# A change to a kernel

A Trainium2 kernel in raw Bass. Each change is traced through the code before it is run; then its result is given, and at the end why.

## The inputs

From the reference program:

~~~python
kernel_name = 'mk_cond_resid_d1_seqx_r2_8d1098'
_drawn_inputs = setup_inputs
def setup_inputs(seed: int=0):
    np.random.seed(seed)
    _w = jnp.asarray
    def _rec_inputs():
        import jax
        import jax.numpy as jnp
        _rk = jax.random.key(seed)
        x = -0.0003929 + 0.9999 * jax.random.normal(jax.random.fold_in(_rk, 1), (64, 128, 2048), jnp.float32)
        _lenS = 128 - jax.random.randint(jax.random.fold_in(_rk, 7), (64,), 0, max(1, 128 // 4) + 1, jnp.int32)
        _lenS2 = 128 - jax.random.randint(jax.random.fold_in(_rk, 8), (64,), 0, max(1, 128 // 4) + 1, jnp.int32)
        itok_B_8_3872 = jax.random.randint(jax.random.fold_in(_rk, 11), (64,), 8, 3873, jnp.int32)
        return (x, itok_B_8_3872)
    x, itok_B_8_3872 = _rec_inputs()
    def _L0_cond_setup():
        import math
        import jax, jax.numpy as jnp
        import numpy as np
        H, N, B, L = (128, 64, 16, 2048)
        DT_MIN, DT_MAX = (0.001, 0.1)
        def _get_kernel(log_dt, C, log_A_real, A_imag, length):
            Cc = C[..., 0] + 1j * C[..., 1]
            dt = jnp.exp(log_dt)
            A = -jnp.exp(log_A_real) + 1j * A_imag
            dtA = A * dt[:, None]
            P = dtA[:, :, None] * jnp.arange(length, dtype=jnp.float32)
            Cs = Cc * (jnp.exp(dtA) - 1.0) / A
            K = 2.0 * jnp.einsum('hn,hnl->hl', Cs, jnp.exp(P)).real
            return K
        key = jax.random.key(seed)
        ks = jax.random.split(key, 6)
        u = jax.random.normal(ks[0], (B, H, L), dtype=jnp.float32)
        length = jax.random.randint(ks[1], (B,), 0, L)
        log_dt = jax.random.uniform(ks[2], (H,), dtype=jnp.float32) * (math.log(DT_MAX) - math.log(DT_MIN)) + math.log(DT_MIN)
        C = jax.random.normal(ks[3], (H, N, 2), dtype=jnp.float32)
        log_A_real = jnp.log(0.5 * jnp.ones((H, N), dtype=jnp.float32))
        A_imag = math.pi * jnp.broadcast_to(jnp.arange(N, dtype=jnp.float32), (H, N))
        D = jax.random.normal(ks[4], (H,), dtype=jnp.float32)
        return {'u': u, 'length': length, 'log_dt': log_dt, 'C': C, 'log_A_real': log_A_real, 'A_imag': A_imag, 'D': D}
    _L0_cond_all = _L0_cond_setup()
    _L0_cond_in = {k: v for k, v in _L0_cond_all.items() if k in ('log_dt', 'C', 'log_A_real', 'A_imag', 'D')}
    del _L0_cond_all
    return {'x': x, 'itok_B_8_3872': itok_B_8_3872, 'L0_cond_log_dt': _L0_cond_in['log_dt'], 'L0_cond_C': _L0_cond_in['C'], 'L0_cond_log_A_real': _L0_cond_in['log_A_real'], 'L0_cond_A_imag': _L0_cond_in['A_imag'], 'L0_cond_D': _L0_cond_in['D']}
def setup_inputs(seed=0):
    import zlib
    import numpy as np
    out = dict(_drawn_inputs(seed))
    spreads = {'L0_cond_log_A_real': (-0.6931471824645996, 0.2)}
    factors = {}
    for name, (base, spread) in spreads.items():
        noise = np.random.default_rng([zlib.crc32(name.encode()), seed]).standard_normal(out[name].shape)
        drawn = base * np.exp(spread * noise) if base else spread * noise
        out[name] = jnp.asarray(drawn.astype(out[name].dtype))
    for name, factor in factors.items():
        out[name] = (out[name] * factor).astype(out[name].dtype)
    return out
~~~

## The kernel

This version passes the check below. Lines that stand in the diff are not repeated here, as marked.

~~~python
import math
from contextlib import ExitStack
import concourse.bass as bass
from concourse import mybir
ALU = mybir.AluOpType
ACT = mybir.ActivationFunctionType
F32 = mybir.dt.float32
F32R = mybir.dt.float32r
I32 = mybir.dt.int32
B, H, L, N = 64, 128, 2048, 64
P = 128
BLK = 128
CHUNK = 2 * BLK
HALF = L // 2
# ... lines 15 to 21 stand in the diff
POWERS = [2 ** k for k in range(11)]
NPOW = len(POWERS)
ZCOLS = [(1, 7), (2, 6), (3, 5), (5, 8)]
HOPS = [(1, 7, 1), (1, 6, 2), (0, 4, 4)]
S_X1, S_X2, S_Y1, S_Y2, S_R = 16, 17, 18, 19, 20
NSPEC = 26
def s4d_kernel(nc, x, length, log_dt, C, log_A_real, A_imag, D, out):
    ctx = ExitStack()
    with ctx:
        def sb(name, shape, dt=F32):
            return ctx.enter_context(nc.sbuf_tensor(name, shape, dt))
        def sem(name):
            return ctx.enter_context(nc.semaphore(name))
        krows = nc.dram_tensor("krows", [H, KROW], F32)
        prm = sb("prm", [P, 1 + N])
        cin = sb("cin", [P, 2 * N])
        aim = sb("aim", [P, N])
        drow = sb("drow", [1, H])
        ilen = sb("ilen", [P, 1], I32)
        flen = sb("flen", [P, 1])
        ex0 = sb("ex0", [P, 1 + N])
        wide = sb("wide", [P, 3 * NPOW * N])
        em1 = sb("em1", [P, N])
        cs = sb("cs", [P, 8, N])
        nat = sb("nat", [P, NSPEC, P])
        spec = sb("spec", [P, NSPEC, H])
        ident = sb("ident", [P, P])
# ... lines 49 to 56 stand in the diff
        q4 = sb("q4", [P, H * 8])
        RV = sb("RV", [P, H, 12])
        bsel = sb("bsel", [P, H, SQ])
        onei = sb("onei", [1, 8, SQ])
# ... lines 61 to 74 stand in the diff
        pf = [sb(f"pf{i}", [P, 2, CHUNK]) for i in range(2)]
        fhi = [sb(f"fhi{i}", [P, CHUNK], F32R) for i in range(2)]
        flo = [sb(f"flo{i}", [P, CHUNK], F32R) for i in range(2)]
        traw = [sb(f"traw{i}", [P, CHUNK]) for i in range(2)]
        thi = [sb(f"thi{i}", [P, CHUNK], F32R) for i in range(2)]
        tlo = [sb(f"tlo{i}", [P, CHUNK], F32R) for i in range(2)]
        npn = NPOW * N
# ... lines 82 to 88 stand in the diff
        ti = wide[:, 2 * npn:3 * npn].bitcast(I32)
        dexp = wide[0:1, 0:H * SQ].rearrange("p (h i) -> p h i", i=SQ)
        ksb = nat[:, 0:SQ, :]
        def bank(name):
            return ctx.enter_context(nc.psum_tensor(name, [P, 512], F32))
        xt = [bank("xt_even"), bank("xt_odd")]
        vb = bank("vb")
        tab = bank("tab")
        yb = [[bank(f"y{i}{k}") for k in range(2)] for i in range(2)]
        pro = [xt[0], xt[1], vb, tab, yb[0][0], yb[0][1], yb[1][0]]
        s_prm = sem("s_prm")
        s_len = sem("s_len")
        s_pool0 = sem("s_pool0")
        s_dve = sem("s_dve")
# ... lines 103 to 112 stand in the diff
        s_gpa = sem("s_gpa")
        s_kz = sem("s_kz")
        s_kd = sem("s_kd")
        s_x = [sem(f"s_x{i}") for i in range(SLOTS)]
        s_out = [sem(f"s_out{i}") for i in range(SLOTS)]
        s_t = [sem(f"s_t{i}") for i in range(2)]
        s_tr = sem("s_tr")
        s_et = sem("s_et")
        s_in = sem("s_in")
# ... lines 122 to 130 stand in the diff
        s_elo = sem("s_elo")
        s_fhi = sem("s_fhi")
        s_flo = sem("s_flo")
        s_thi = sem("s_thi")
        s_tlo = sem("s_tlo")
        s_pred = sem("s_pred")
        s_pf = sem("s_pf")
        s_r = sem("s_r")
        x_v = x.rearrange("b h (m f t) -> h f b m t", f=2, t=CHUNK)
        o_v = out.rearrange("b h (m f t) -> h f b m t", f=2, t=CHUNK)
        def groups(eng, body):
            for j in range(SLOTS):
                body(0, j)
# ... lines 144 to 168 stand in the diff
                link(eng.tensor_tensor(b, t2[:, part, :, old], s, ALU.mult))
                link(eng.tensor_tensor(t1[:, part, :, new], a, b, ALU.subtract))
                eng.tensor_tensor(a, t2[:, part, :, old], c, ALU.mult)
                link(eng.tensor_tensor(b, t1[:, part, :, old], s, ALU.mult))
                link(eng.tensor_tensor(t2[:, part, :, new], a, b, ALU.add))
                m *= 2
        block = ctx.enter_context(nc.Block())
        @block.sync
        def _(sp):
            sp.dma_start(prm[:, 0:1], log_dt.rearrange("(h a) -> h a", a=1)).then_inc(s_prm, 16)
            sp.dma_start(prm[:, 1:1 + N], log_A_real).then_inc(s_prm, 16)
            sp.dma_start(cin[:], C.rearrange("h n c -> h (n c)")).then_inc(s_prm, 16)
            sp.dma_start(aim[:], A_imag).then_inc(s_prm, 16)
            sp.dma_start(drow[:], D.rearrange("(a h) -> a h", a=1)).then_inc(s_prm, 16)
            for f in range(2):
# ... lines 184 to 198 stand in the diff
            sp.wait_ge(s_ksb, 4)
            for c in range(8):
                dst = bass.AP(krows.ap().tensor, c * KROW, [[SQ, SQ], [8 * KROW, SQ], [1, SQ]])
                sp.dma_start(dst, ksb[c * SQ:(c + 1) * SQ, :, c * SQ:(c + 1) * SQ]).then_inc(s_kd, 16)
            sp.wait_ge(s_kz, 16)
# ... lines 204 to 227 stand in the diff
            def link(ins):
                done[0] += 1
                ins.then_inc(s_gp, 1)
                pool.wait_ge(s_gp, done[0])
            link(pool.memset(zpad[:], 0.0))
            link(pool.memset(ident[:], 0.0))
            link(pool.affine_select(out=ident[:], in_=ident[:], compare_op=ALU.not_equal, fill=1.0, base=0,
                                    pattern=[[-1, P]], channel_multiplier=1))
            link(pool.tensor_tensor(dmask[:], ident[:, 0:N], ident[:, N:2 * N], ALU.add))
            link(pool.memset(onei[:], 0.0))
# ... lines 238 to 329 stand in the diff
            def link(ins):
                done[0] += 1
                ins.then_inc(s_dve, 1)
                dve.wait_ge(s_dve, done[0])
            LOG2E = 1.0 / math.log(2.0)
            LN2A = 0.693359375
            LN2B = math.log(2.0) - LN2A
            ROUND = 1.5 * 2.0 ** 23
            def exp(dst, src, n, minus1=None):
                k, r, q, i = ta[:, 0:n], tb[:, 0:n], tc_[:, 0:n], ti[:, 0:n]
                link(dve.tensor_scalar(r, src, -87.0, 87.0, ALU.max, ALU.min))
                link(dve.tensor_scalar(k, r, LOG2E, ROUND, ALU.mult, ALU.add))
                link(dve.tensor_scalar(k, k, ROUND, None, ALU.subtract))
                link(dve.scalar_tensor_tensor(out=r, in0=k, scalar=-LN2A, in1=r, op0=ALU.mult, op1=ALU.add))
                link(dve.scalar_tensor_tensor(out=r, in0=k, scalar=-LN2B, in1=r, op0=ALU.mult, op1=ALU.add))
                dve.tensor_scalar(i, k, 127.0, float(2 ** 23), ALU.add, ALU.mult)
                link(dve.tensor_scalar(q, r, 1.0 / math.factorial(7), None, ALU.mult))
                for d in range(6, 0, -1):
                    link(dve.scalar_tensor_tensor(out=q, in0=q, scalar=1.0 / math.factorial(d), in1=r,
                                                  op0=ALU.add, op1=ALU.mult))
                two_k = i.bitcast(F32)
                link(dve.scalar_tensor_tensor(out=dst, in0=q, scalar=1.0, in1=two_k, op0=ALU.add, op1=ALU.mult))
                if minus1 is not None:
                    m = minus1.shape[1]
                    link(dve.tensor_tensor(q[:, 0:m], q[:, 0:m], two_k[:, 0:m], ALU.mult))
                    link(dve.scalar_tensor_tensor(out=minus1, in0=two_k[:, 0:m], scalar=-1.0, in1=q[:, 0:m],
                                                  op0=ALU.add, op1=ALU.add))
            dve.wait_ge(s_prm, 16 * 5)
            exp(ex0[:], prm[:], 1 + N)
            dt = ex0[:, 0:1]
            link(dve.tensor_scalar(arg[:, 0, :], ex0[:, 1:1 + N], dt, -1.0, ALU.mult, ALU.mult))
            link(dve.tensor_scalar(ang[:, 0, :], aim[:], dt, None, ALU.mult))
            for k in range(1, NPOW):
                dve.tensor_scalar(arg[:, k, :], arg[:, 0, :], float(POWERS[k]), None, ALU.mult)
                ins = dve.tensor_scalar(ang[:, k, :], ang[:, 0, :], float(POWERS[k]), None, ALU.mult)
            link(ins)
            c1 = 6.28125
            c2 = round((2 * math.pi - c1) * 2 ** 21) / 2 ** 21
            c3 = 2 * math.pi - c1 - c2
            flat = ang.rearrange("p k n -> p (k n)")
            link(dve.tensor_scalar(ta, flat, 1.0 / (2 * math.pi), ROUND, ALU.mult, ALU.add))
            link(dve.tensor_scalar(ta, ta, ROUND, None, ALU.subtract))
            for c in (c1, c2, c3):
                link(dve.scalar_tensor_tensor(out=flat, in0=ta, scalar=-c, in1=flat, op0=ALU.mult, op1=ALU.add))
            link(dve.tensor_scalar(flat, flat, 3.1415925, -3.1415925, ALU.min, ALU.max))
            dve.tensor_copy(cs[:, 0, 0:1], ex0[:, 0:1]).then_inc(s_ang, 1)
            exp(mag.rearrange("p k n -> p (k n)"), arg.rearrange("p k n -> p (k n)"), NPOW * N, em1[:])
            dve.wait_ge(s_sin, 1)
            m, s, f = (t.rearrange("p k n -> p (k n)") for t in (mag, sh, sn))
# ... lines 379 to 385 stand in the diff
            l1i = lim[:, 0, :]
            dve.tensor_tensor(dn, ar, ar, ALU.mult)
            link(dve.tensor_tensor(t1, ai, ai, ALU.mult))
            link(dve.tensor_tensor(dn, dn, t1, ALU.add))
            link(dve.reciprocal(dn, dn))
            dve.tensor_tensor(n1, l1i, ai, ALU.mult)
            link(dve.tensor_tensor(t1, l1r, ar, ALU.mult))
            link(dve.tensor_tensor(n1, n1, t1, ALU.subtract))
            dve.tensor_tensor(n2, l1r, ai, ALU.mult)
            link(dve.tensor_tensor(t1, l1i, ar, ALU.mult))
            link(dve.scalar_tensor_tensor(out=n2, in0=n2, scalar=-1.0, in1=t1, op0=ALU.mult, op1=ALU.subtract))
            link(dve.tensor_tensor(n1, n1, dn, ALU.mult))
            link(dve.tensor_tensor(n2, n2, dn, ALU.mult))
            c_re = cin[:].rearrange("p (n c) -> p c n", c=2)[:, 0, :]
            c_im = cin[:].rearrange("p (n c) -> p c n", c=2)[:, 1, :]
            dve.tensor_tensor(cr, c_re, n1, ALU.mult)
            link(dve.tensor_tensor(t1, c_im, n2, ALU.mult))
            link(dve.tensor_tensor(cr, cr, t1, ALU.subtract))
            dve.tensor_tensor(ci, c_re, n2, ALU.mult)
            link(dve.tensor_tensor(t1, c_im, n1, ALU.mult))
            link(dve.tensor_tensor(ci, ci, t1, ALU.add))
# ... lines 407 to 415 stand in the diff
            put(S_X2, im, lre[:, 0, :], -1.0)
            put(S_Y1, re, cr, 2.0)
            put(S_Y1, im, ci, -2.0)
            put(S_Y2, re, ci, 2.0)
            put(S_Y2, im, cr, 2.0)
            for q in range(3):
                put(S_R + 2 * q, re, lre[:, 8 + q, :])
                put(S_R + 2 * q, im, lim[:, 8 + q, :], -1.0)
                put(S_R + 2 * q + 1, re, lim[:, 8 + q, :])
                ins = put(S_R + 2 * q + 1, im, lre[:, 8 + q, :])
            ins.then_inc(s_nat, 1)
            dve.wait_ge(s_len, 32)
            link(dve.tensor_copy(flen[:], ilen[:]))
            dve.wait_ge(s_pool0, 1)
            link(dve.tensor_scalar(mask[:], mask[:], flen[:, 0:1], None, ALU.is_lt))
            for k in range(2):
# ... lines 432 to 507 stand in the diff
                mm = pe.matmul(o, onei[:].rearrange("p c i -> p (c i)"),
# ... lines 509 to 587 stand in the diff
    import concourse.bacc as _bacc
    from concourse import mybir as _mybir
    from concourse.bass_utils import run_bass_kernel_spmd as _run
    nc = _bacc.Bacc("TRN2", target_bir_lowering=False, num_devices=1)
    arrays, args = {}, []
    for name in _INS:
        a = _np.ascontiguousarray(inputs[name])
        arrays[f"in_{name}_dram"] = a
        args.append(nc.dram_tensor(f"in_{name}_dram", a.shape, _mybir.dt.from_np(a.dtype), kind="ExternalInput").ap())
    out = nc.dram_tensor("out_0_dram", inputs["x"].shape, _mybir.dt.float32, kind="ExternalOutput").ap()
    s4d_kernel(nc, *args, out)
    r = _run(nc, [arrays], core_ids=[0])
    return r.results[0]["out_0_dram"]
~~~

## The check

Each version is built for the chip and then run in the instruction-level simulator with its race detector on. The run must end, and the outputs must be finite and agree with the reference within bounds. A version can fail by a data race, a semaphore race, a deadlock, NaN or inf, wrong values, a read of memory that it has not written, or a refusal by the build. The simulator fills memory that was never written with NaN and refuses most reads of bytes that still belong to an earlier tile.

## Change 1, to the kernel above

~~~diff
--- before.py
+++ after.py
@@ -15,7 +15,7 @@
 CPH = HALF // CHUNK
 NC = 2 * CPH
 SQ = 16
-SLOTS = 4
+SLOTS = 6
 GROUPS = H // SLOTS
 KROW = 384
 PAD = BLK - 1
@@ -49,8 +49,8 @@
         dmask = sb("dmask", [P, N])
         W1 = sb("W1", [P, 2, H, SQ])
         W2 = sb("W2", [P, 2, H, SQ])
-        B1 = sb("B1", [P, 2, H, SQ])
-        B2 = sb("B2", [P, 2, H, SQ])
+        B1 = sb("B1", [P, 1, H, SQ])
+        B2 = sb("B2", [P, 1, H, SQ])
         q1 = sb("q1", [P, H * 8])
         q2 = sb("q2", [P, H * 8])
         q3 = sb("q3", [P, H * 8])
@@ -61,14 +61,13 @@
         zpad = sb("zpad", [P, PAD + 2])
         mask = sb("mask", [P, HALF], I32)
         xs = [sb(f"xs{i}", [P, HALF]) for i in range(SLOTS)]
-        uhi = [sb(f"uhi{i}", [P, NC * B], F32R) for i in range(2)]
-        ulo = [sb(f"ulo{i}", [P, NC * B], F32R) for i in range(2)]
+        uhi = [[sb(f"uhi{i}{p}", [P, NC * B], F32R) for p in range(2)] for i in range(2)]
+        ulo = [[sb(f"ulo{i}{p}", [P, NC * B], F32R) for p in range(2)] for i in range(2)]
         uod = [sb(f"uod{i}", [P, NC * B]) for i in range(2)]
         zhi = [sb(f"zhi{i}", [P, NC * B], F32R) for i in range(2)]
         zlo = [sb(f"zlo{i}", [P, NC * B], F32R) for i in range(2)]
-        ehi = [sb(f"ehi{i}", [P, P], F32R) for i in range(2)]
-        elo = [sb(f"elo{i}", [P, P], F32R) for i in range(2)]
-        eod = [sb(f"eod{i}", [P, P]) for i in range(2)]
+        ehi = [sb(f"ehi{i}", [P, 2 * P], F32R) for i in range(2)]
+        elo = [sb(f"elo{i}", [P, 2 * P], F32R) for i in range(2)]
         rot = [sb(f"rot{i}", [P, 12, N], F32R) for i in range(2)]
         tw1 = sb("tw1", [P, 2, SQ, SQ])
         tw2 = sb("tw2", [P, 2, SQ, SQ])
@@ -82,7 +81,7 @@
         def view(t, a=0):
             return t[:, a:a + npn].rearrange("p (k n) -> p k n", n=N)
         ta, tb, tc_, arg = q1[:, 0:npn], q2[:, 0:npn], q3[:, 0:npn], view(q4)
-        mag, lre = view(xs[2]), view(xs[3])
+        mag, lre = view(xs[4]), view(xs[5])
         flatb = bsel[:].rearrange("p h i -> p (h i)")
         sn, sh = view(flatb), view(flatb, npn)
         ang, lim = view(wide), view(wide, npn)
@@ -103,10 +102,15 @@
         s_gp = sem("s_gp")
         s_ang = sem("s_ang")
         s_sin = sem("s_sin")
+        s_lam = sem("s_lam")
+        s_nata = sem("s_nata")
         s_nat = sem("s_nat")
         s_turn = sem("s_turn")
         s_spec = sem("s_spec")
         s_btab = sem("s_btab")
+        s_dexp = sem("s_dexp")
+        s_ytab = sem("s_ytab")
+        s_bsel = sem("s_bsel")
         s_tabs = sem("s_tabs")
         s_k = sem("s_k")
         s_ksb = sem("s_ksb")
@@ -122,9 +126,9 @@
         s_l = sem("s_l")
         s_intra = sem("s_intra")
         s_y = sem("s_y")
-        s_uhi = sem("s_uhi")
+        s_uhi = [sem(f"s_uhi{p}") for p in range(2)]
+        s_ulo = [sem(f"s_ulo{p}") for p in range(2)]
         s_uod = sem("s_uod")
-        s_ulo = sem("s_ulo")
         s_zhi = sem("s_zhi")
         s_zlo = sem("s_zlo")
         s_ehi = sem("s_ehi")
@@ -144,25 +148,21 @@
             with eng.Fori(1, GROUPS - 1) as g:
                 for j in range(SLOTS):
                     body(g, j)
-            for j in range(SLOTS):
-                body(GROUPS - 1, j)
-        def forward(t):
-            return t[:, 1, :].rearrange("p (i j) -> p i j", j=SQ)[:, ::-1, :]
-        def three_d(t):
-            return t[:].rearrange("p (i j) -> p i j", j=SQ)
+            for h in range((GROUPS - 1) * SLOTS, H):
+                body(h // SLOTS, h % SLOTS)
+        def on(g, j, d):
+            return g + (j + d) // SLOTS, (j + d) % SLOTS
         def chan(g, j):
             return g * SLOTS + j
-        def is_last(g, j, ahead=1):
-            return isinstance(g, int) and chan(g, j) + ahead >= H
-        def is_first(g, j, back=1):
-            return isinstance(g, int) and chan(g, j) < back
-        def double(eng, link, t1, t2, part, back, first, ua, ub):
+        def exists(g, j, d):
+            return not isinstance(g, int) or 0 <= chan(g, j) + d < H
+        def double(eng, link, t1, t2, part, first, ua, ub):
             m = 1
             for k in range(4):
                 c = spec[:, 2 * (first + k), :].unsqueeze(2).broadcast_to([P, H, m])
                 s = spec[:, 2 * (first + k) + 1, :].unsqueeze(2).broadcast_to([P, H, m])
-                old = slice(SQ - m, SQ) if back else slice(0, m)
-                new = slice(SQ - 2 * m, SQ - m) if back else slice(m, 2 * m)
+                old = slice(SQ - m, SQ)
+                new = slice(SQ - 2 * m, SQ - m)
                 a = ua[:, 0:H * m].rearrange("p (h m) -> p h m", m=m)
                 b = ub[:, 0:H * m].rearrange("p (h m) -> p h m", m=m)
                 eng.tensor_tensor(a, t1[:, part, :, old], c, ALU.mult)
@@ -184,15 +184,16 @@
                 sp.dma_start(ilen[f * B:(f + 1) * B, :], length.rearrange("(b a) -> b a", a=1)).then_inc(s_len, 16)
             def load_x(g, j):
                 for f in range(2):
-                    sp.dma_start(xs[j][f * B:(f + 1) * B, :].rearrange("p (m t) -> p m t", t=CHUNK), x_v[chan(g, j), f]).then_inc(s_x[j], 16)
-            def store(h, j):
+                    sp.dma_start(xs[j][f * B:(f + 1) * B, :].rearrange("p (m t) -> p m t", t=CHUNK),
+                                 x_v[chan(g, j), f]).then_inc(s_x[j], 16)
+            def store(g, j):
                 for f in range(2):
-                    sp.dma_start(o_v[h, f], xs[j][f * B:(f + 1) * B, :].rearrange("p (m t) -> p m t", t=CHUNK)).then_inc(s_out[j], 16)
+                    sp.dma_start(o_v[chan(g, j), f],
+                                 xs[j][f * B:(f + 1) * B, :].rearrange("p (m t) -> p m t", t=CHUNK)).then_inc(s_out[j], 16)
             def load_t(g, j):
-                row = krows.ap()
-                src = bass.AP(row.tensor, chan(g, j) * KROW, [[1, P], [1, CHUNK]])
+                src = bass.AP(krows.ap().tensor, chan(g, j) * KROW, [[1, P], [1, CHUNK]])
                 sp.dma_start(traw[j % 2][:], src).then_inc(s_t[j % 2], 16)
-            for j in range(2):
+            for j in range(3):
                 load_x(0, j)
             sp.wait_ge(s_pool0, 1)
             sp.dma_start(krows.ap()[:, CHUNK:CHUNK + PAD], zpad[:, 0:PAD]).then_inc(s_kz, 16)
@@ -204,24 +205,23 @@
             sp.wait_ge(s_kd, 16 * 8)
             for j in range(2):
                 load_t(0, j)
-            def channel(g, j):
+            def slot(g, j):
                 h = chan(g, j)
-                if not is_first(g, j):
-                    pj = (j - 1) % SLOTS
+                if exists(g, j, 3):
+                    if exists(g, j, -3):
+                        sp.wait_ge(s_out[(j + 3) % SLOTS], 32 * on(g, j, 3)[0])
+                    load_x(*on(g, j, 3))
+                if exists(g, j, 2):
+                    sp.wait_ge(s_intra, h + 1)
+                    load_t(*on(g, j, 2))
+                if exists(g, j, -1):
                     sp.wait_ge(s_pred, 2 * h)
-                    store(h - 1, pj)
-                if not is_last(g, j, 2):
-                    if not is_first(g, j, 2):
-                        k = (g if j >= 2 else g - 1)
-                        sp.wait_ge(s_out[(j + 2) % SLOTS], 32 * (k + 1))
-                    load_x(g + (j + 2) // SLOTS, (j + 2) % SLOTS)
-                    sp.wait_ge(s_intra, h + 1)
-                    load_t(g + (j + 2) // SLOTS, (j + 2) % SLOTS)
-            groups(sp, channel)
+                    store(*on(g, j, -1))
+            groups(sp, slot)
             sp.wait_ge(s_pred, 2 * H)
-            store(H - 1, SLOTS - 1)
+            store((H - 1) // SLOTS, (H - 1) % SLOTS)
             for j in range(SLOTS):
-                sp.wait_ge(s_out[j], 32 * GROUPS)
+                sp.wait_ge(s_out[j], 32 * len(range(j, H, SLOTS)))
         @block.gpsimd
         def _(pool):
             done = [0]
@@ -238,92 +238,107 @@
             link(pool.memset(onei[:, :, SQ - 1:SQ], 1.0))
             link(pool.iota(mask[0:B, :], pattern=[[2 * CHUNK, CPH], [1, CHUNK]], base=0, channel_multiplier=0))
             link(pool.iota(mask[B:P, :], pattern=[[2 * CHUNK, CPH], [1, CHUNK]], base=CHUNK, channel_multiplier=0))
-            pool.memset(B1[:, 1, :, 0:1], 1.0)
-            pool.memset(B2[:, 1, :, 0:1], 0.0).then_inc(s_pool0, 1)
+            pool.memset(B1[:, 0, :, SQ - 1:SQ], 1.0)
+            pool.memset(B2[:, 0, :, SQ - 1:SQ], 0.0).then_inc(s_pool0, 1)
             pool.wait_ge(s_pool0, 1)
             pool.wait_ge(s_spec, 7)
-            double(pool, link, B1, B2, 1, False, 0, q3, q4)
+            double(pool, link, B1, B2, 0, 0, q3, q4)
+            pool.drain().then_inc(s_btab, 1)
             link(pool.memset(dexp, 0.0))
             pool.wait_ge(s_prm, 16 * 5)
-            pool.tensor_scalar(dexp[:, :, SQ - 1], drow[:], 1.0, None, ALU.add)
-            pool.tensor_copy(B1[:, 0, :, :], B1[:, 1, :, ::-1])
-            link(pool.tensor_copy(B2[:, 0, :, :], B2[:, 1, :, ::-1]))
-            link(pool.tensor_copy(bsel[0:N], B1[0:N, 0, :, :]))
-            pool.tensor_copy(bsel[N:P], B2[N:P, 0, :, :]).then_inc(s_btab, 1)
-            pool.wait_ge(s_btab, 1)
+            pool.tensor_scalar(dexp[:, :, SQ - 1], drow[:], 1.0, None, ALU.add).then_inc(s_dexp, 1)
             pool.wait_ge(s_tabs, 1)
             def channel(g, j):
                 h, k = chan(g, j), j % 2
-                if not is_first(g, j, 2):
+                if exists(g, j, -2):
                     pool.wait_ge(s_et, h - 1)
                     pool.wait_ge(s_flo, h - 1)
                 w1 = W1[:, :, h].unsqueeze(3).broadcast_to([P, 2, SQ, SQ])
                 w2 = W2[:, :, h].unsqueeze(3).broadcast_to([P, 2, SQ, SQ])
-                b1 = B1[:, :, h].unsqueeze(2).broadcast_to([P, 2, SQ, SQ])
-                b2 = B2[:, :, h].unsqueeze(2).broadcast_to([P, 2, SQ, SQ])
-                if not is_first(g, j, 1):
+                b1 = B1[:, 0, h].unsqueeze(1).unsqueeze(1).broadcast_to([P, 2, SQ, SQ])
+                b2 = B2[:, 0, h].unsqueeze(1).unsqueeze(1).broadcast_to([P, 2, SQ, SQ])
+                if exists(g, j, -1):
                     pool.wait_ge(s_pf, h)
                 pool.tensor_tensor(tw1[:], w1, b1, ALU.mult).then_inc(s_gpa, 1)
                 pool.tensor_tensor(tw2[:], w2, b2, ALU.mult).then_inc(s_gpa, 1)
                 pool.wait_ge(s_gpa, 2 * h + 2)
                 pool.tensor_tensor(pf[k][:], tw1[:].rearrange("p a b c -> p a (b c)"),
                                    tw2[:].rearrange("p a b c -> p a (b c)"), ALU.subtract).then_inc(s_pf, 1)
-                if not is_first(g, j, 2):
+                if exists(g, j, -2):
                     pool.wait_ge(s_l, 3 * h - 3)
                 pool.tensor_tensor(rot[k][:], dmask[:].unsqueeze(1).broadcast_to([P, 12, N]),
                                    RV[:, h].unsqueeze(2).broadcast_to([P, 12, N]), ALU.mult).then_inc(s_r, 1)
             groups(pool, channel)
         @block.scalar
         def _(act):
+            def copy(dst, src):
+                return act.activation(dst, src, ACT.Copy)
             act.wait_ge(s_ang, 1)
             flat = ang.rearrange("p k n -> p (k n)")
             act.activation(sn.rearrange("p k n -> p (k n)"), flat, ACT.Sin)
             act.activation(sh.rearrange("p k n -> p (k n)"), flat, ACT.Sin, scale=0.5).then_inc(s_sin, 1)
+            act.wait_ge(s_lam, 1)
+            for part in (slice(0, N), slice(N, 2 * N)):
+                copy(nat[:, 0:16:2, part], lre[:, 0:8, :])
+                ins = copy(nat[:, 1:16:2, part], lim[:, 0:8, :])
+            ins.then_inc(s_nata, 1)
             for q in range((NSPEC + 3) // 4):
                 n = min(4, NSPEC - 4 * q)
                 act.wait_ge(s_turn, q + 1)
-                act.activation(spec[:, 4 * q:4 * q + n, :].rearrange("p a h -> p (a h)"), pro[q][:, 0:n * P],
-                               ACT.Copy).then_inc(s_spec, 1)
+                copy(spec[:, 4 * q:4 * q + n, :].rearrange("p a h -> p (a h)"), pro[q][:, 0:n * P]).then_inc(s_spec, 1)
+            act.wait_ge(s_btab, 1)
+            copy(bsel[0:N], B1[0:N, 0]).then_inc(s_bsel, 1)
+            copy(bsel[N:P], B2[N:P, 0]).then_inc(s_bsel, 1)
             for q in range(4):
                 act.wait_ge(s_k, q + 1)
-                act.activation(ksb[:, 4 * q:4 * q + 4, :].rearrange("p a h -> p (a h)"), pro[q][:],
-                               ACT.Copy).then_inc(s_ksb, 1)
-            def turned(g, j):
-                h, k = chan(g, j), j % 2
-                act.wait_ge(s_tr, 2 * h + 1)
-                act.activation(uhi[k][:], xt[0][:], ACT.Copy).then_inc(s_uhi, 1)
-                act.wait_ge(s_tr, 2 * h + 2)
-                act.activation(uod[k][:], xt[1][:], ACT.Copy).then_inc(s_uod, 1)
-            def tables(g, j):
-                h, k = chan(g, j), j % 2
-                act.wait_ge(s_et, h + 1)
-                act.activation(eod[k][:], tab[:, P:2 * P], ACT.Copy)
-                act.activation(ehi[k][:], tab[:, 0:P], ACT.Copy).then_inc(s_ehi, 1)
-                act.activation(three_d(fhi[k]), forward(pf[k]), ACT.Copy).then_inc(s_fhi, 1)
-                act.wait_ge(s_t[k], 16 * (2 * g + j // 2 + 1))
-                act.activation(thi[k][:], traw[k][:, ::-1], ACT.Copy).then_inc(s_thi, 1)
-            def states(g, j, level):
-                k = j % 2
+                copy(ksb[:, 4 * q:4 * q + 4, :].rearrange("p a h -> p (a h)"), pro[q][:]).then_inc(s_ksb, 1)
+            def x_high(g, j, par):
+                act.wait_ge(s_tr, 2 * chan(g, j) + 1 + par)
+                copy(uhi[j % 2][par][:], xt[par][:]).then_inc(s_uhi[par], 1)
+            def x_odd(g, j):
+                act.wait_ge(s_ulo[1], chan(g, j) + 1)
+                copy(uod[j % 2][:], xt[1][:]).then_inc(s_uod, 1)
+            def e_high(g, j):
+                act.wait_ge(s_et, chan(g, j) + 1)
+                copy(ehi[j % 2][:], tab[:, 0:2 * P]).then_inc(s_ehi, 1)
+            def f_high(g, j):
+                act.wait_ge(s_pf, chan(g, j) + 1)
+                copy(fhi[j % 2][:], pf[j % 2][:, 1, ::-1]).then_inc(s_fhi, 1)
+            def t_high(g, j):
+                act.wait_ge(s_t[j % 2], 16 * (chan(g, 0) // 2 + j // 2 + 1))
+                copy(thi[j % 2][:], traw[j % 2][:, ::-1]).then_inc(s_thi, 1)
+            def z_high(g, j, level):
+                h = chan(g, j)
+                if level:
+                    act.wait_ge(s_l, 3 * h + level)
+                else:
+                    act.wait_ge(s_in, h + 1)
                 a, b = (B * c for c in ZCOLS[level])
-                act.activation(zhi[k][:, a:b], vb[:, a:b], ACT.Copy).then_inc(s_zhi, 1)
-            tables(0, 0)
-            turned(0, 0)
-            def channel(g, j):
-                h = chan(g, j)
-                nxt = (g + (j + 1) // SLOTS, (j + 1) % SLOTS)
-                act.wait_ge(s_in, h + 1)
-                states(g, j, 0)
-                act.wait_ge(s_l, 3 * h + 1)
-                states(g, j, 1)
-                if not is_last(g, j):
-                    tables(*nxt)
-                act.wait_ge(s_l, 3 * h + 2)
-                states(g, j, 2)
-                act.wait_ge(s_l, 3 * h + 3)
-                states(g, j, 3)
-                if not is_last(g, j):
-                    turned(*nxt)
-            groups(act, channel)
+                copy(zhi[j % 2][:, a:b], vb[:, a:b]).then_inc(s_zhi, 1)
+            def slot(g, j):
+                one, two = on(g, j, 1), on(g, j, 2)
+                has1, has2 = exists(g, j, 1), exists(g, j, 2)
+                if has1:
+                    f_high(*one)
+                    x_odd(*one)
+                    z_high(*one, 0)
+                    t_high(*one)
+                    z_high(*one, 1)
+                if has2:
+                    x_high(*two, 0)
+                if has1:
+                    z_high(*one, 2)
+                if has2:
+                    x_high(*two, 1)
+                    e_high(*two)
+                if has1:
+                    z_high(*one, 3)
+            act.wait_ge(s_ksb, 4)
+            e_high(0, 0)
+            x_high(0, 0, 0)
+            x_high(0, 0, 1)
+            slot(-1, SLOTS - 1)
+            groups(act, slot)
         @block.vector
         def _(dve):
             done = [0]
@@ -379,7 +394,8 @@
             link(dve.scalar_tensor_tensor(out=ta, in0=s, scalar=-2.0, in1=s, op0=ALU.mult, op1=ALU.mult))
             dve.tensor_tensor(lim.rearrange("p k n -> p (k n)"), m, f, ALU.mult)
             link(dve.tensor_tensor(ta, m, ta, ALU.mult))
-            link(dve.tensor_tensor(lre.rearrange("p k n -> p (k n)"), m, ta, ALU.add))
+            dve.tensor_tensor(lre.rearrange("p k n -> p (k n)"), m, ta, ALU.add).then_inc(s_lam, 1)
+            dve.wait_ge(s_lam, 1)
             l1r, l1i, n1, n2, dn, t1, cr, ci = (cs[:, i, :] for i in range(8))
             ar, ai = ex0[:, 1:1 + N], aim[:]
             link(dve.tensor_tensor(l1r, em1[:], ta[:, 0:N], ALU.add))
@@ -407,9 +423,6 @@
             re, im = slice(0, N), slice(N, 2 * N)
             def put(row, part, src, factor=1.0):
                 return dve.tensor_scalar(nat[:, row, part], src, factor, None, ALU.mult)
-            for part in (re, im):
-                dve.tensor_copy(nat[:, 0:16:2, part], lre[:, 0:8, :])
-                dve.tensor_copy(nat[:, 1:16:2, part], lim[:, 0:8, :])
             put(S_X1, re, lre[:, 0, :])
             put(S_X1, im, lim[:, 0, :])
             put(S_X2, re, lim[:, 0, :])
@@ -432,76 +445,90 @@
                 dve.memset(zhi[k][:, 0:B].bitcast(F32), 0.0)
                 dve.memset(zlo[k][:, 0:B].bitcast(F32), 0.0)
             dve.wait_ge(s_spec, 7)
+            dve.tensor_copy(W1[:, 1, :, SQ - 1], spec[:, S_Y1, :])
+            dve.tensor_copy(W2[:, 1, :, SQ - 1], spec[:, S_Y2, :])
             dve.tensor_copy(W1[:, 0, :, SQ - 1], spec[:, S_X1, :])
-            dve.tensor_copy(W2[:, 0, :, SQ - 1], spec[:, S_X2, :])
-            dve.tensor_copy(W1[:, 1, :, SQ - 1], spec[:, S_Y1, :])
-            link(dve.tensor_copy(W2[:, 1, :, SQ - 1], spec[:, S_Y2, :]))
-            double(dve, link, W1, W2, 1, True, 4, q1, q2)
-            double(dve, link, W1, W2, 0, True, 4, q1, q2)
+            link(dve.tensor_copy(W2[:, 0, :, SQ - 1], spec[:, S_X2, :]))
+            double(dve, link, W1, W2, 1, 4, q1, q2)
+            dve.tensor_copy(cs[:, 0, 0:1], ex0[:, 0:1]).then_inc(s_ytab, 1)
+            double(dve, link, W1, W2, 0, 4, q1, q2)
             rv = RV[:].rearrange("p h (q l c) -> p q l c h", q=3, l=2)
             for q in range(3):
                 link(dve.tensor_copy(rv[:, q, 0].bitcast(F32R), spec[:, S_R + 2 * q:S_R + 2 * q + 2, :]))
                 link(dve.tensor_tensor(rv[:, q, 1], spec[:, S_R + 2 * q:S_R + 2 * q + 2, :], rv[:, q, 0],
                                        ALU.subtract))
             dve.tensor_copy(cs[:, 0, 0:1], ex0[:, 0:1]).then_inc(s_tabs, 1)
-            def states(g, j, level):
-                h, k = chan(g, j), j % 2
+            def less(dst, src, high):
+                return dve.tensor_tensor(dst, src, high.bitcast(F32), ALU.subtract)
+            def x_low(g, j, par):
+                dve.wait_ge(s_uhi[par], chan(g, j) + 1)
+                less(ulo[j % 2][par][:], xt[par][:], uhi[j % 2][par][:]).then_inc(s_ulo[par], 1)
+            def e_low(g, j):
+                dve.wait_ge(s_ehi, chan(g, j) + 1)
+                less(elo[j % 2][:], tab[:, 0:2 * P], ehi[j % 2][:]).then_inc(s_elo, 1)
+            def f_low(g, j):
+                dve.wait_ge(s_fhi, chan(g, j) + 1)
+                less(flo[j % 2][:], pf[j % 2][:, 1, ::-1], fhi[j % 2][:]).then_inc(s_flo, 1)
+            def t_low(g, j):
+                dve.wait_ge(s_thi, chan(g, j) + 1)
+                less(tlo[j % 2][:], traw[j % 2][:, ::-1], thi[j % 2][:]).then_inc(s_tlo, 1)
+            def z_low(g, j, level):
                 a, b = (B * c for c in ZCOLS[level])
-                dve.wait_ge(s_zhi, 4 * h + level + 1)
-                dve.tensor_tensor(zlo[k][:, a:b], vb[:, a:b], zhi[k][:, a:b].bitcast(F32),
-                                  ALU.subtract).then_inc(s_zlo, 1)
-            def turned(g, j):
-                h, k = chan(g, j), j % 2
-                dve.wait_ge(s_uhi, h + 1)
-                dve.tensor_tensor(ulo[k][:], xt[0][:], uhi[k][:].bitcast(F32), ALU.subtract).then_inc(s_ulo, 1)
-            def tables(g, j):
-                h, k = chan(g, j), j % 2
-                dve.wait_ge(s_ehi, h + 1)
-                dve.tensor_tensor(elo[k][:], tab[:, 0:P], ehi[k][:].bitcast(F32), ALU.subtract).then_inc(s_elo, 1)
-                dve.wait_ge(s_fhi, h + 1)
-                dve.tensor_tensor(three_d(flo[k]), forward(pf[k]), three_d(fhi[k]).bitcast(F32),
-                                  ALU.subtract).then_inc(s_flo, 1)
-                dve.wait_ge(s_thi, h + 1)
-                dve.tensor_tensor(tlo[k][:], traw[k][:, ::-1], thi[k][:].bitcast(F32), ALU.subtract).then_inc(s_tlo, 1)
+                dve.wait_ge(s_zhi, 4 * chan(g, j) + level + 1)
+                less(zlo[j % 2][:, a:b], vb[:, a:b], zhi[j % 2][:, a:b]).then_inc(s_zlo, 1)
             def choose(g, j, part):
                 a = part * 512
                 dve.copy_predicated(xs[j][:, a:a + 512], mask[:, a:a + 512], yb[j % 2][part][:]).then_inc(s_pred, 1)
-            tables(0, 0)
-            turned(0, 0)
-            def channel(g, j):
+            def slot(g, j):
                 h = chan(g, j)
-                nxt = (g + (j + 1) // SLOTS, (j + 1) % SLOTS)
-                prv = (g if j else g - 1, (j - 1) % SLOTS)
-                if not is_first(g, j):
+                one, two, back = on(g, j, 1), on(g, j, 2), on(g, j, -1)
+                has1, has2, hasb = exists(g, j, 1), exists(g, j, 2), exists(g, j, -1)
+                if hasb:
                     dve.wait_ge(s_y, 2 * h)
-                states(g, j, 0)
-                if not is_first(g, j):
-                    choose(*prv, 0)
-                states(g, j, 1)
-                if not is_last(g, j):
-                    tables(*nxt)
-                states(g, j, 2)
-                if not is_first(g, j):
-                    choose(*prv, 1)
-                states(g, j, 3)
-                if not is_last(g, j):
-                    turned(*nxt)
-            groups(dve, channel)
+                if has1:
+                    f_low(*one)
+                if hasb:
+                    choose(*back, 0)
+                if has1:
+                    z_low(*one, 0)
+                if hasb:
+                    choose(*back, 1)
+                if has1:
+                    t_low(*one)
+                    z_low(*one, 1)
+                if has2:
+                    x_low(*two, 0)
+                if has1:
+                    z_low(*one, 2)
+                if has2:
+                    e_low(*two)
+                if has1:
+                    z_low(*one, 3)
+                if has2:
+                    x_low(*two, 1)
+            e_low(0, 0)
+            x_low(0, 0, 0)
+            x_low(0, 0, 1)
+            slot(-1, SLOTS - 1)
+            groups(dve, slot)
             for part in range(2):
                 dve.wait_ge(s_y, 2 * H - 1 + part)
-                choose(GROUPS - 1, SLOTS - 1, part)
+                choose((H - 1) // SLOTS, (H - 1) % SLOTS, part)
         @block.tensor
         def _(pe):
             pe.wait_ge(s_pool0, 1)
-            pe.wait_ge(s_nat, 1)
+            pe.wait_ge(s_nata, 1)
             for q in range((NSPEC + 3) // 4):
                 n = min(4, NSPEC - 4 * q)
+                if q == 4:
+                    pe.wait_ge(s_nat, 1)
                 for r in range(n):
                     mm = pe.transpose(pro[q][:, r * P:(r + 1) * P], nat[:, 4 * q + r, :], ident[:])
                 mm.then_inc(s_turn, 1)
             pe.wait_ge(s_spec, 7)
-            pe.wait_ge(s_btab, 1)
-            pe.wait_ge(s_tabs, 1)
+            pe.wait_ge(s_bsel, 2)
+            pe.wait_ge(s_dexp, 1)
+            pe.wait_ge(s_ytab, 1)
             for g in range(H // 8):
                 o = pro[g // 4][:, (g % 4) * P:(g % 4 + 1) * P]
                 pe.matmul(o, W1[:, 1, 8 * g:8 * g + 8, :].rearrange("p c i -> p (c i)"), bsel[:, 8 * g:8 * g + 8, :].rearrange("p c i -> p (c i)"), start=True, stop=False)
@@ -509,79 +536,105 @@
                                dexp[:, 8 * g:8 * g + 8, :].rearrange("p c i -> p (c i)"), start=False, stop=True)
                 if g % 4 == 3:
                     mm.then_inc(s_k, 1)
-            def turn_x(g, j):
-                h = chan(g, j)
+            def turn_x(g, j, par):
                 pe.wait_ge(s_x[j], 32 * (g + 1))
-                for par in range(2):
-                    for c in range(CPH):
-                        b = 2 * c + par
-                        mm = pe.transpose(xt[par][:, c * P:(c + 1) * P], xs[j][:, b * BLK:(b + 1) * BLK], ident[:])
-                    mm.then_inc(s_tr, 1)
+                for c in range(CPH):
+                    b = 2 * c + par
+                    mm = pe.transpose(xt[par][:, c * P:(c + 1) * P], xs[j][:, b * BLK:(b + 1) * BLK], ident[:])
+                mm.then_inc(s_tr, 1)
             def turn_e(g, j):
-                h, k = chan(g, j), j % 2
-                pe.wait_ge(s_pf, h + 1)
-                pe.transpose(tab[:, 0:P], pf[k][:, 0, 0:P], ident[:])
-                pe.transpose(tab[:, P:2 * P], pf[k][:, 0, P:2 * P], ident[:]).then_inc(s_et, 1)
+                pe.wait_ge(s_pf, chan(g, j) + 1)
+                pe.transpose(tab[:, 0:P], pf[j % 2][:, 0, 0:P], ident[:])
+                pe.transpose(tab[:, P:2 * P], pf[j % 2][:, 0, P:2 * P], ident[:]).then_inc(s_et, 1)
             def three(o, a_hi, a_lo, b_hi, b_lo, start, stop):
                 pe.matmul(o, a_hi, b_hi, start=start, stop=False, skip_group_check=True)
                 pe.matmul(o, a_hi, b_lo, start=False, stop=False, skip_group_check=True)
                 return pe.matmul(o, a_lo, b_hi, start=False, stop=stop, skip_group_check=True)
-            def toeplitz(g, j, c):
-                k = j % 2
-                o = yb[k][c // 2][:, (c % 2) * CHUNK:(c % 2 + 1) * CHUNK]
-                b = slice(c * P, (c + 1) * P)
-                three(o, uhi[k][:, b], ulo[k][:, b], thi[k][:], tlo[k][:], c % 2 == 0, False)
-                return pe.matmul(o[:, BLK:2 * BLK], uod[k][:, b], traw[k][:, :BLK - 1:-1], start=False, stop=False,
-                                 skip_group_check=True)
+            def chunk_sums(g, j):
+                h, k = chan(g, j), j % 2
+                cols = slice(0, (NC - 1) * B)
+                pe.wait_ge(s_elo, h + 1)
+                if exists(g, j, -1):
+                    pe.wait_ge(s_zlo, 4 * h)
+                for par in range(2):
+                    pe.wait_ge(s_ulo[par], h + 1)
+                    e = slice(par * P, (par + 1) * P)
+                    mm = three(vb[:, B:NC * B], ehi[k][:, e], elo[k][:, e], uhi[k][par][:, cols],
+                               ulo[k][par][:, cols], par == 0, False)
+                mm.then_inc(s_in, 1)
             def hop(g, j, level):
-                k = j % 2
+                h, k = chan(g, j), j % 2
+                if level == 0:
+                    pe.wait_ge(s_r, h + 1)
+                pe.wait_ge(s_zlo, 4 * h + level + 1)
                 a, b, by = HOPS[level]
-                w = [rot[k][:, 4 * level + 2 * i:4 * level + 2 * i + 2, :].rearrange("p c n -> p (c n)") for i in range(2)]
+                w = [rot[k][:, 4 * level + 2 * i:4 * level + 2 * i + 2, :].rearrange("p c n -> p (c n)")
+                     for i in range(2)]
                 cols = slice(B * a, B * b)
                 three(vb[:, B * (a + by):B * (b + by)], w[0], w[1], zhi[k][:, cols], zlo[k][:, cols], False,
                       level == 2).then_inc(s_l, 1)
+            def y_cols(g, j, c):
+                return yb[j % 2][c // 2][:, (c % 2) * CHUNK:(c % 2 + 1) * CHUNK]
+            def toep_even(g, j, c):
+                k, b = j % 2, slice(c * P, (c + 1) * P)
+                if c == 0:
+                    pe.wait_ge(s_tlo, chan(g, j) + 1)
+                    if exists(g, j, -2):
+                        pe.wait_ge(s_pred, 2 * chan(g, j) - 2)
+                three(y_cols(g, j, c), uhi[k][0][:, b], ulo[k][0][:, b], thi[k][:], tlo[k][:], c % 2 == 0, False)
+            def toep_odd(g, j, c):
+                k, b = j % 2, slice(c * P, (c + 1) * P)
+                if c == 0:
+                    pe.wait_ge(s_uod, chan(g, j) + 1)
+                mm = pe.matmul(y_cols(g, j, c)[:, BLK:2 * BLK], uod[k][:, b], traw[k][:, :BLK - 1:-1], start=False,
+                               stop=False, skip_group_check=True)
+                if c == CPH - 1:
+                    mm.then_inc(s_intra, 1)
+            def from_state(g, j, c):
+                k, b = j % 2, slice(c * P, (c + 1) * P)
+                if c == 0:
+                    pe.wait_ge(s_flo, chan(g, j) + 1)
+                mm = three(y_cols(g, j, c), zhi[k][:, b], zlo[k][:, b], fhi[k][:], flo[k][:], False, c % 2 == 1)
+                if c % 2:
+                    mm.then_inc(s_y, 1)
+            def slot(g, j):
+                here, one, two = (g, j), on(g, j, 1), on(g, j, 2)
+                has0, has1, has2 = exists(g, j, 0), exists(g, j, 1), exists(g, j, 2)
+                if has1:
+                    chunk_sums(*one)
+                if has0:
+                    pe.wait_ge(s_zlo, 4 * chan(g, j) + 4)
+                    toep_even(*here, 0)
+                    toep_odd(*here, 0)
+                    toep_even(*here, 1)
+                    toep_odd(*here, 1)
+                    toep_even(*here, 2)
+                if has1:
+                    hop(*one, 0)
+                if has0:
+                    toep_odd(*here, 2)
+                    toep_even(*here, 3)
+                    toep_odd(*here, 3)
+                if has2:
+                    turn_x(*two, 0)
+                if has1:
+                    hop(*one, 1)
+                if has2:
+                    turn_x(*two, 1)
+                    turn_e(*two)
+                if has0:
+                    from_state(*here, 0)
+                if has1:
+                    hop(*one, 2)
+                if has0:
+                    for c in range(1, CPH):
+                        from_state(*here, c)
             pe.wait_ge(s_ksb, 4)
             turn_e(0, 0)
-            turn_x(0, 0)
-            def channel(g, j):
-                h, k = chan(g, j), j % 2
-                nxt = (g + (j + 1) // SLOTS, (j + 1) % SLOTS)
-                pe.wait_ge(s_uod, h + 1)
-                pe.wait_ge(s_ulo, h + 1)
-                pe.wait_ge(s_elo, h + 1)
-                if not is_first(g, j):
-                    pe.wait_ge(s_zlo, 4 * h)
-                cols = slice(0, (NC - 1) * B)
-                o = vb[:, B:NC * B]
-                three(o, ehi[k][:], elo[k][:], uhi[k][:, cols], ulo[k][:, cols], True, False)
-                pe.matmul(o, eod[k][:], uod[k][:, cols], start=False, stop=False, skip_group_check=True).then_inc(s_in, 1)
-                pe.wait_ge(s_tlo, h + 1)
-                if not is_first(g, j, 2):
-                    pe.wait_ge(s_pred, 2 * h - 2)
-                toeplitz(g, j, 0)
-                toeplitz(g, j, 1)
-                pe.wait_ge(s_r, h + 1)
-                pe.wait_ge(s_zlo, 4 * h + 1)
-                hop(g, j, 0)
-                toeplitz(g, j, 2)
-                if not is_last(g, j):
-                    turn_e(*nxt)
-                pe.wait_ge(s_zlo, 4 * h + 2)
-                hop(g, j, 1)
-                toeplitz(g, j, 3).then_inc(s_intra, 1)
-                pe.wait_ge(s_zlo, 4 * h + 3)
-                hop(g, j, 2)
-                if not is_last(g, j):
-                    turn_x(*nxt)
-                pe.wait_ge(s_flo, h + 1)
-                pe.wait_ge(s_zlo, 4 * h + 4)
-                for c in range(CPH):
-                    b = slice(c * P, (c + 1) * P)
-                    mm = three(yb[k][c // 2][:, (c % 2) * CHUNK:(c % 2 + 1) * CHUNK], zhi[k][:, b], zlo[k][:, b],
-                               fhi[k][:], flo[k][:], False, c % 2 == 1)
-                    if c % 2:
-                        mm.then_inc(s_y, 1)
-            groups(pe, channel)
+            turn_x(0, 0, 0)
+            turn_x(0, 0, 1)
+            slot(-1, SLOTS - 1)
+            groups(pe, slot)
 _INS = ['x', 'itok_B_8_3872', 'L0_cond_log_dt', 'L0_cond_C', 'L0_cond_log_A_real', 'L0_cond_A_imag', 'L0_cond_D']
 def kernel(**inputs):
     import numpy as _np
~~~

### Trace

1. The diff in order.
- `SLOTS` goes from 4 to 6, so `GROUPS` is 21. `B1`/`B2` lose a part. `uhi`/`ulo` become two buffers per parity, `ehi`/`elo` double, `eod` goes. `mag`, `lre` move to `xs[4]`, `xs[5]`.
- New semaphores: `s_lam`, `s_nata`, `s_dexp`, `s_ytab`, `s_bsel`, and pairs `s_uhi`, `s_ulo`.
- `groups`, `on`, `exists`, `double`: the tail and neighbour indices, doubling always backwards.
- Sync: x loads run three ahead, `load_t` two ahead, the store comes last.
- Pool: `B1`/`B2` built backwards; `dexp` signalled apart; `rot` as before.
- Scalar: copies of `lre`/`lim` into `nat`, copies into `bsel`, and a new slot order.
- Vector: the matching new order; `choose` comes early in a slot.
- Tensor: channel h+1's chunk sums and hops are interleaved with channel h's `toep_*` and `from_state`; the transposes are for channel h+2.

2. Indices. The first group gives h 0..5, the loop runs groups 1..19 (h 6..119), and the tail runs h 120..127 with the last two as (21,0) and (21,1). Six is even, so `j % 2` is h % 2. `slot(-1, 5)` has h = -1, `on` gives (0,0) and (0,1), and `exists` for 0 and -1 is false. At h = 127 every successor is absent. The counts cover every channel once.

3. Are the x slots recycled safely? Slot h loads h+3 into the place of h-3. For h=3 it is (1,0), waiting `s_out[0]` for 32, both halves of channel 0's store, issued in slot 1. For h=6 it is (1,3), waiting 32 for channel 3. The final waits use `len(range(j, H, SLOTS))`: 22 for j=0 and 1, 21 for the others. Full multiples are waited on, as the Trainium skill's DMA page demands. `lre` in `xs[5]` is overwritten by the load in slot 2, after `s_kd`, hence after all its readers.

4. Is space exceeded? The two B tables give back 16384 bytes per partition; x slots add 8192, `uhi`/`ulo` 8192, `ehi`/`elo` 2048, and `eod` returns 1024. Growth is 1024 bytes. The listed buffers sum to about 206.9 thousand bytes against the about 208 KiB usable, more than 5 KiB clear.

5. Preamble. `nat` rows 0..15 come from Scalar after `s_lam`, which rides on the write of `lre`; the earlier `lim` write precedes a linked instruction. Tensor takes rows 0..15 after `s_nata`, and waits `s_nat` at `q == 4`, where row 16 starts. `bsel` is filled from `B1`/`B2` after `s_btab`, whose drain follows the doubling; its old contents `sn`/`sh` were read before `s_lam`. `dexp` overlays `wide` after `s_spec` 7, which follows every read of `lim`. The matmuls need only `W1[:, 1]`, signalled by `s_ytab` after its doubling is linked. Nothing remains open there.

6. Steady buffers, Tensor slot h. Are `xt`, `tab` and `uhi` free when channel h+2 is transposed? `chunk_sums(h+1)` waited on `s_elo` and both `s_ulo`, so Vector has finished with them. `x_odd(h+1)` reads `xt[1]` ahead of `z_high(h+1, 0)` on the Scalar queue; `hop(h+1, 0)` waits `s_zlo` behind that, and `turn_x(h+2, 1)` comes later. `uhi[k][0]` for h+2 is written after `turn_x(h+2, 0)`, later than `toep_even(h, 3)`. These are ordered.

7. `vb` and the z buffers. `z_high(h+1, 0)` writes `zhi[(h+1)%2]`, last read by `from_state(h-1)`. It waits `s_in` for h+2, raised by `chunk_sums(h+1)`, which follows `from_state(h-1, 3)` on Tensor. Tensor matmuls complete in program order by the Trainium skill's tensor engine page, so that holds. Hops wait on `s_zlo` of the same level, keeping the readers of bank `vb` apart from its writer. `thi[k]` is written by `t_high(h+1)` after that same `s_in` wait.

8. `fhi[k]`: who holds off `f_high(h+1)` from the reads of `from_state(h-1)`? The writer on Scalar is the first thing in slot h: `act.wait_ge(s_pf[...]` in effect `act.wait_ge(s_pf, chan(g, j) + 1)`, then `copy(fhi[j % 2][:], ...)`. Take h=1: `f_high(2)` writes `fhi[0]` after `s_pf >= 3`. The readers are `from_state(0, c)`, c = 0..3, in Tensor slot 0, with `fhi[k][:]` as moving operand.
Scalar's preceding instruction is `z_high(1, 3)`, which waits `s_l >= 6`. That value is raised by `hop(1, 2)`. In Tensor slot 0 the order is `from_state(*here, 0)`, `hop(*one, 2)`, then `for c in range(1, CPH): from_state(*here, c)`. So `s_l` = 6 covers only c = 0; nine matmuls on `fhi[0]` come after it.

9. Can `s_pf >= 3` carry the missing order? Pool's channel 2 waits `s_et >= 1`, `s_flo >= 1` and `s_pf >= 2`, and the `rot` before it on channel 1 has no `s_l` wait. `s_flo >= 1` is `f_low(0)`, done in slot -1. None depends on `s_y`. The wait that does cover the readers, `dve.wait_ge(s_y, 2 * h)`, stands on Vector before `f_low(2)`; it protects `flo`, yet Scalar waits on nothing from Vector between `z_high(1, 3)` and `f_high(2)`. Earlier Scalar waits in slot 0, such as `s_et` for channel 2, come from `turn_e` ahead of `from_state(0, 0)`.

10. The middle trip h=10 is the same: `f_high(11)` writes `fhi[1]` after `s_l >= 33`, raised by `hop(10, 2)`, with `from_state(9, 1..3)` still to read `fhi[1]`. In the old code `tables(*nxt)` stood after `s_l` for hop level 0 of channel h, behind the whole state part of h-1; with channel h's hops now issued ahead of `from_state(h-1, 1..3)`, that cover is lost. In time the overlap is also plausible: after `hop(1, 2)`, Scalar has one copy of B*3 columns, while Tensor has nine 256-column matmuls.

11. Remaining places. `rot[k]` waits `s_l` for h-2's three hops. `yb[k]` is rewritten after `s_pred` 2h-2. `load_t(h+2)` waits `s_intra` h+1, after `traw` reads. `pf[k]` reuse waits `s_et` and `s_flo` h-1. For liveness, Vector's `s_y` wait in slot h needs only Tensor slot h-1, which needs `z_low(h, 2)` and level 3's predecessors from Vector slot h-1; no cycle appears.

12. Weighing: the unordered write of `fhi[k]` against `from_state` of two channels earlier recurs from h=1 on and is present on every schedule as a missing edge. If the values were overwritten the result would be wrong, but the race detector should meet the pair first. The forecast is a data race on `fhi`.

Verdict before the run: it fails with a data race (chance of passing: 6 in 100).

### Result

The version failed with a data race.

~~~text
RaceCondition: Single-core race (core 0)
WRITE(fhi0) without proper synchronization with prior op READ(fhi0) which is PE instruction #146, but this WRITE is only synchronized with PE instructions through #137.
Prior Instruction I-2349 :  PE Matmult out=[dt.float32@y01_set+256:[[512, 128], [1, 256]]] in=[dt.float32r@fhi0_set:[[256, 128], [1, 256]], dt.float32r@zlo0_set+384:[[512, 128], [1, 128]]] start_tensor_calc=False stop_tensor_calc=True tile_size=(128, 128) tile_position=(0, 0)  update:S[s_y]++1
Current Instruction I-888 : ACT Activation wait:S[s_pf]>=3 out=[dt.float32r@fhi0_set:[[256, 128], [1, 256]]] in=[dt.float32@pf0_set+511:[[512, 128], [-1, 256]], 0, 1, 0] func=ActivationFunctionType.Copy  update:S[s_fhi]++1
~~~

## Trying a fix

Steps 8 and 9 found this fault. The write is I-888, `f_high` of channel 2; the read, PE #146, is the last matmul of `from_state(0, 3)`; #137 ends `hop(1, 2)`. Scalar needs its own wait on `s_y` for channel h-2, so that `fhi` is free.

~~~diff
--- before.py
+++ after.py
@@ -303,4 +303,6 @@
                 copy(ehi[j % 2][:], tab[:, 0:2 * P]).then_inc(s_ehi, 1)
             def f_high(g, j):
+                if exists(g, j, -2):
+                    act.wait_ge(s_y, 2 * chan(g, j) - 2)
                 act.wait_ge(s_pf, chan(g, j) + 1)
                 copy(fhi[j % 2][:], pf[j % 2][:, 1, ::-1]).then_inc(s_fhi, 1)
~~~

For channel 2 the wait is for `s_y` at 2, raised by `from_state(0, 3)`; in general all readers of the same `fhi` buffer are counted. In slot h it asks only for Tensor slot h-1, which needs Scalar's work of slot h-1, so no cycle arises. Later increments follow in Tensor order. No bytes are added. The other reused buffers recount as ordered; a hidden second fault in the large change is the main risk. Chance of passing: 88 in 100.

The patched version passed the check.

The pass confirms the missing order and shows no second fault behind it in the simulator; the patched version was not run on a chip. The patch cures the fault and keeps the whole change. It gives up only the overlap of Scalar's `fhi` copy, and of what queues behind it, with the state matmuls of the channel two back. The printed lines show another way to get the same order, which was not run: with `f_high(*one)` placed behind `z_high(*one, 0)` on Scalar, the `s_in` wait there, raised by `chunk_sums` after the whole of `from_state` for the channel two back, would cover the readers.

## Why change 1 failed

The deciding rule is in the Trainium skill's architecture page: engines run in parallel, and unsynchronised access to the same memory is a real hazard. Before the change, `tables(*nxt)` stood behind the wait for the channel's first hop, and Tensor issued that hop after all of the previous channel's state matmuls. A chip has the same missing edge and could feed matmuls the wrong filter; how often was not run.

The trace in hindsight. The forecast was right. One count in step 8 is false: of the nine matmuls after `hop(1, 2)` only six read `fhi[0]`, because the middle one of each `three` takes `flo[0]`; the missing order is unaffected. Step 8 decided it, by placing that hop inside the state part, and step 9 shut the remaining routes. Step 10's 33 recounts as 3*10+3, and step 4's growth to 1024 bytes. Because the patched version adds only this wait and passes, the result also supports steps 3 to 7 and 11 on space, slot reuse and liveness in the simulator. Step 10's remark on relative durations was plausibility, not run.

To carry over. When one channel's work is interleaved with another's and a double-buffer refill moves to the head of a slot, find the exact matmul whose increment the writer last waited on, and count the readers issued after it. Then see whether any other wait before the write covers those readers, directly or through another engine; if none does, the write races.
